# A change to a kernel

A Trainium2 kernel in Tile. Each change is traced through the code before it is run; then its result is given, and at the end why.

## The inputs

The reference program's inputs, by name, type and shape:

~~~text
L0_attn_x: float32 [4, 1024, 128]
L0_attn_Wz0: float32 [128, 128]
L0_attn_bz0: float32 [128]
L0_attn_Wh0: float32 [128, 128]
L0_attn_bh0: float32 [128]
L0_attn_Wz1: float32 [128, 128]
L0_attn_bz1: float32 [128]
L0_attn_Wh1: float32 [128, 128]
L0_attn_bh1: float32 [128]
L0_ffn_slot_init: float32 [64, 128]
L0_ffn_w1: float32 [256, 64]
L0_ffn_b1: float32 [64]
L0_ffn_w2: float32 [64, 64]
L0_ffn_b2: float32 [64]
L0_ffn_tau: float32 [1]
L0_ffn_Wih: float32 [384, 128]
L0_ffn_Whh: float32 [384, 128]
L0_ffn_bih: float32 [384]
L0_ffn_bhh: float32 [384]
L0_ffn_wq: float32 [128, 32]
L0_ffn_bq: float32 [32]
L0_ffn_wk: float32 [128, 32]
L0_ffn_bk: float32 [32]
L0_ffn_wv: float32 [128, 128]
L0_ffn_bv: float32 [128]
L0_ffn_ln_g: float32 [128]
L0_ffn_ln_b: float32 [128]
L0_ffn_wvp: float32 [128, 128]
L0_ffn_bvp: float32 [128]
L0_ffn_wo: float32 [128, 128]
L0_ffn_bo: float32 [128]
L1_attn_Wq: float32 [128, 128]
L1_attn_bq: float32 [128]
L1_attn_Wk: float32 [128, 128]
L1_attn_bk: float32 [128]
L1_attn_Wv: float32 [128, 128]
L1_attn_bv: float32 [128]
L1_attn_Wo: float32 [128, 128]
L1_attn_bo: float32 [128]
L1_attn_sample_idx: int32 [35]
L1_ffn_gate_w: float32 [2, 128]
L1_ffn_w1: float32 [2, 128, 512]
L1_ffn_b1: float32 [2, 512]
L1_ffn_w2: float32 [2, 512, 128]
L1_ffn_b2: float32 [2, 128]
L1_ffn_sw1: float32 [128, 512]
L1_ffn_sb1: float32 [512]
L1_ffn_sw2: float32 [512, 128]
L1_ffn_sb2: float32 [128]
L2_attn_Wq: float32 [128, 1024]
L2_attn_bq: float32 [1024]
L2_attn_Wk: float32 [128, 1024]
L2_attn_bk: float32 [1024]
L2_attn_Wv: float32 [128, 1024]
L2_attn_bv: float32 [1024]
L2_attn_Wo: float32 [1024, 128]
L2_attn_bo: float32 [128]
L2_ffn_router_w: float32 [8, 128]
L2_ffn_w13: float32 [8, 128, 512]
L2_ffn_w2: float32 [8, 256, 128]
L3_attn_norm_w: float32 [128]
L3_attn_skip_w: float32 [256, 128]
L3_attn_in_w: float32 [256, 128]
L3_attn_conv_w: float32 [256, 1, 4]
L3_attn_conv_b: float32 [256]
L3_attn_wd1: float32 [64, 256]
L3_attn_wd2: float32 [256, 64]
L3_attn_wd2_b: float32 [256]
L3_attn_wb: float32 [16, 256]
L3_attn_wc: float32 [16, 256]
L3_attn_A_log: float32 [256, 16]
L3_attn_W_D: float32 [256]
L3_attn_out_w: float32 [128, 256]
L3_ffn_Wr: float32 [128, 8]
L3_ffn_br: float32 [8]
L3_ffn_W1: float32 [8, 128, 512]
L3_ffn_b1: float32 [8, 512]
L3_ffn_W2: float32 [8, 512, 128]
L3_ffn_b2: float32 [8, 128]
~~~

## The kernel

This version passes the check below. Parts that the changes do not touch are left out, as marked.

~~~python
import math
from contextlib import ExitStack, nullcontext
from itertools import chain, islice
import numpy as np
import concourse.bass as bass
import concourse.tile as tile
from concourse import mybir
F32 = mybir.dt.float32
I32 = mybir.dt.int32
U32 = mybir.dt.uint32
AF = mybir.ActivationFunctionType
ALU = mybir.AluOpType
AX = mybir.AxisListType
B, T, D = 4, 1024, 128
P = 128
NC = T // P
EPS = 1e-5
NS, TOPK, DQ, DH = 64, 8, 32, 64
NH1, HD1, NU, NSAMP = 16, 8, 35, 35
HU = NH1 * NU
JR, NJ = 112, 5
HS = NSAMP + 1
HID1 = 512
NH2, HD2 = 16, 64
VW = HD2 + 1
# ... lines 26 to 30 left out
ND = DDELTA + 1 + 2 * NST
F3 = 512
TOP_P = 0.8
NEG = -3.0e38
SYNC = mybir.DependencyInfo(mybir.DependencyClass.Sync, mybir.DependencyReason.DATA)
def weave(*gens):
    gens = list(gens)
    while gens:
        for g in gens[:]:
            if next(g, gens) is gens:
                gens.remove(g)
class Net:
    def __init__(self, ctx, tc, io):
        self.tc, self.nc, self.io = tc, tc.nc, io
        nc = self.nc
        self.const = ctx.enter_context(tc.tile_pool(name="const", bufs=1))
        self.sm = ctx.enter_context(tc.tile_pool(name="small", bufs=2))
        c = self.const
        self.xN = [c.tile([P, NC, D], F32, name=f"xN{b}") for b in range(B)]
        self.xT = [c.tile([P, T], F32, name=f"xT{b}") for b in range(B)]
# ... lines 51 to 60 left out
        self.ones = c.tile([P, P], F32, name="ones")
        nc.vector.memset(self.ones, 1.0)
    def banks(self, **tags):
        ctx = ExitStack()
        self.psq = {
            t: ctx.enter_context(
                self.tc.tile_pool(name=f"ps_{t}", bufs=n, space=bass.MemoryType.PSUM)
            )
            for t, n in tags.items()
        }
        return ctx
    def bank(self, tag):
        return lambda shape, name: self.psb(tag, shape, name)
    def load(self, name, shape, pool=None, tag=None, eng=None):
        pool = pool or self.const
        t = pool.tile(shape, F32, name=f"sb_{name}", tag=tag or f"sb_{name}")
        src = self.io[name]
        (eng or self.nc.sync).dma_start(out=t, in_=src)
        return t
    def col(self, name, n=P, i=0):
        o = COLS[name][0] + i
        return self.cols[0:n, o : o + 1]
    def psb(self, tag, shape, name):
        free = int(np.prod(shape[1:]))
        p, o = self.psq[tag], 0
        if isinstance(p, tuple):
            p, o = p
        else:
            p = p.tile([P, 512], F32, name=name, tag=tag)
        v = p[0 : shape[0], o : o + free]
        if len(shape) == 3:
            v = v.rearrange("p (a b) -> p a b", b=shape[2])
        return v
    def mm(self, out, lhsT, rhs, start=True, stop=True):
        return self.nc.tensor.matmul(out=out, lhsT=lhsT, rhs=rhs, start=start, stop=stop)
    def tr(self, out, in_):
        n = in_.shape[0]
        self.nc.tensor.transpose(out, in_, self.ident[0:n, 0:n])
    def to_features(self, src, b, c0, g, ps=None):
        for c1 in range(0, g, 4):
            n = min(4, g - c1)
            pt = ps([P, n, P], "pt")
            for c in range(n):
                self.tr(pt[:, c, :], src[:, c1 + c, :])
            o = (c0 + c1) * P
            self.nc.scalar.copy(
                self.xT[b][:, o : o + n * P], pt.rearrange("p a b -> p (a b)")
            )
    def rsqrt(self, x, out, y, t):
        v = self.nc.vector
        i32 = mybir.dt.int32
        v.tensor_scalar(
            y.bitcast(i32), x.bitcast(i32), -0.5, float(0x5F375A86), ALU.mult, ALU.add
        )
        for k in range(3):
            v.tensor_mul(t, y, y)
            v.scalar_tensor_tensor(t, t, -0.5, x, ALU.mult, ALU.mult)
            v.scalar_tensor_tensor(out if k == 2 else y, t, 1.5, y, ALU.add, ALU.mult)
    def norm(self, *a, **k):
        for f in self.norm_parts(*a, **k):
            pass
    def norm_parts(self, pool, r, b, c0, g, last=False, ps=None, act=False, slow=False, rows=True):
        nc = self.nc
        st = self.sm.tile([P, g, 6], F32, name="ln_st")
        mv = ps([P, g, 2], "pmv") if act and "ff" in self.psq else self.sm.tile([P, g, 2], F32, name="ln_mv")
        for c in range(g):
            nc.vector.bn_stats(st[:, c, :], r[:, c, :])
        for c in range(g):
            nc.vector.bn_aggr(mv[:, c, :], st[:, c, :])
        if slow:
            yield
        rs = self.sm.tile([P, g], F32, name="ln_rs")
        sd = self.sm.tile([P, g], F32, name="ln_sd")
        sy = self.sm.tile([P, g], F32, name="ln_sy")
        st = self.sm.tile([P, g], F32, name="ln_t")
        nc.vector.tensor_single_scalar(sd, mv[:, :, 1], EPS, ALU.add)
        self.rsqrt(sd, rs, sy, st)
        if act:
            nm = self.sm.tile([P, g], F32, name="ln_nm")
            nc.vector.scalar_tensor_tensor(nm, mv[:, :, 0], -1.0, rs, ALU.mult, ALU.mult)
        if slow:
            yield
        for c in range(g):
            x = self.xN[b][:, c0 + c, :]
            if act:
                nc.scalar.activation(
                    x, r[:, c, :], AF.Identity, bias=nm[:, c : c + 1], scale=rs[:, c : c + 1]
                )
            else:
                nc.vector.tensor_scalar(
                    x, r[:, c, :], mv[:, c, 0:1], rs[:, c : c + 1], ALU.subtract, ALU.mult
                )
        x = self.xN[b][:, c0 : c0 + g, :]
        if last:
            nc.sync.dma_start(
                out=self.io["out"][b, c0 * P : (c0 + g) * P, :].rearrange(
                    "(c p) d -> p c d", p=P
                ),
                in_=x,
            )
        elif rows:
            yield
            if slow:
                yield
            self.to_features(x, b, c0, g, ps)
    def l0_load(self, pool):
        def ld(name, *shape):
            return self.load(name, list(shape), pool)
        return dict(
            w1=ld("w_slot1", P, 2, DH),
            w2=ld("w_slot2", DH + 1, NS),
            wg=ld("w_gru", P, 2, 3 * D),
            wa=ld("w_slota", P, 2 * DQ + 3 * D),
            rows=ld("slot_rows", NS, 3, D),
        )
    def l0_gru(self, b, ps, w, nb, wp):
# ... lines 177 to 180 left out
        for ly in range(2):
            hv = wp.tile([P, T], F32, name="gru_h", bufs=8)
            for h in range(2):
# ... lines 184 to 186 left out
                g = wp.tile([P, 512], F32, name="gru_g")
                nc.scalar.activation(g, ph, AF.Sigmoid, bias=self.col(f"bh{ly}"))
                nc.vector.scalar_tensor_tensor(
                    g, ph, nb[:, 2 + ly : 3 + ly], g, ALU.add, ALU.max
# ... lines 191 to 193 left out
                z = wp.tile([P, 512], F32, name="gru_z")
                nc.scalar.activation(z, pz, AF.Sigmoid, bias=self.col(f"bz{ly}"))
                a = wp.tile([P, 512], F32, name="gru_a")
                nc.scalar.activation(a, pz, AF.Sigmoid, bias=nb[:, ly : ly + 1], scale=-1.0)
                yield
                nc.gpsimd.tensor_mul(z, z, g)
                yield
                nc.vector.tensor_tensor_scan(
                    hv[:, s], a, z, hv[:, 511:512] if h else 0.5, ALU.mult, ALU.add
                )
                yield
            src = hv
        r = wp.tile([P, T], F32, name="gru_h", bufs=8).rearrange("p (c d) -> p c d", d=D)
        for h in range(2):
            c1 = 4 * h
            pt = ps([P, 4, P], "pt")
# ... lines 210 to 212 left out
            yield
            yield from self.norm_parts(wp, r[:, c1 : c1 + 4, :], b, c1, 4, ps=ps, act=True)
            yield
    def l0_slots(self, W, sp):
        nc = self.nc
        slots = sp.tile([P, NS], F32, name="slots")
        nc.sync.dma_start(out=slots, in_=self.io["slotT"])
        s2 = sp.tile([P, 2, NS], F32, name="slots2")
        nc.vector.tensor_copy(s2, slots[:, None, :].to_broadcast([P, 2, NS]))
        smean = sp.tile([P, 1], F32, name="smean")
        nc.vector.reduce_sum(smean, slots, AX.X)
        nc.vector.tensor_scalar_mul(smean, smean, 1.0 / NS)
        pb = self.psb("g0", [DH, 1], "pb")
        self.mm(pb, W["w1"][:, 1, :], smean)
        hb = sp.tile([DH, 1], F32, name="hb")
        nc.vector.tensor_add(hb, pb, self.col("s_b1", DH))
        rt = sp.tile([P, 1], F32, name="rt")
        nc.vector.tensor_scalar_mul(rt, self.col("tau"), -1.0)
        nc.vector.tensor_max(rt, rt, self.col("tau"))
        nc.vector.tensor_scalar_add(rt, rt, 0.1)
        nc.vector.reciprocal(rt, rt)
        brz = sp.tile([P, 3], F32, name="brz")
        for i in range(3):
# ... lines 236 to 239 left out
        W["alT"] = [sp.tile([NS + 1, T], F32, name=f"alT{b}") for b in range(B)]
        for b in range(B):
            nc.gpsimd.memset(W["alT"][b][NS : NS + 1, :], 1.0)
        W["siT"] = [sp.tile([P, 2, NS], F32, name=f"siT{i}") for i in range(2)]
        W["svo"] = [sp.tile([NS + 1, 2, D], F32, name=f"svo{i}") for i in range(2)]
        for i in range(2):
            nc.sync.dma_start(out=W["svo"][i][NS : NS + 1], in_=self.io["s_bo2"])
    def l0_route(self, b, ps, W, wp):
        nc, alT = self.nc, W["alT"][b]
        hT = wp.tile([DH + 1, T], F32, name="hT")
        nc.gpsimd.memset(hT[DH : DH + 1, :], 1.0)
        for h in range(2):
            s = slice(h * 512, h * 512 + 512)
            ph = ps([DH, 512], "ph")
            self.mm(ph, W["w1"][:, 0, :], self.xT[b][:, s])
            nc.scalar.activation(hT[0:DH, s], ph, AF.Gelu, bias=W["hb"])
        yield
        pl = ps([P, NC, NS], "pl")
        for k in range(NC):
            self.mm(pl[:, k, :], hT[:, k * P : (k + 1) * P], W["w2"])
        lg = wp.tile([P, NC, NS], F32, name="lg")
        nc.scalar.copy(lg, pl)
        top = wp.tile([P, NC, 8], F32, name="top")
        rep = wp.tile([P, NC, NS], F32, name="rep")
# ... lines 264 to 266 left out
        ex = wp.tile([P, NC, NS], F32, name="ex")
# ... lines 268 to 270 left out
        nc.vector.tensor_tensor(rep, rep, pl, ALU.not_equal)
        nc.scalar.activation(ex, ex, AF.Exp, scale=W["rt"])
        yield
        nc.vector.tensor_mul(ex, ex, rep)
        es = wp.tile([P, NC], F32, name="es")
        nc.vector.reduce_sum(es, ex, AX.X)
        nc.vector.reciprocal(es, es)
        al = wp.tile([P, NC, NS], F32, name="al")
        nc.gpsimd.tensor_mul(al, ex, es[:, :, None].to_broadcast([P, NC, NS]))
        yield
        dn = wp.tile([NS, 2], F32, name="dn2")
        for h in range(2):
            pt = ps([NS, 4, P], "pt")
# ... lines 284 to 295 left out
        rd = wp.tile([NS, 1], F32, name="rd")
        nc.vector.tensor_scalar(rd, dn[:, 0:1], dn[:, 1:2], 1e-8, ALU.add, ALU.add)
        nc.vector.reciprocal(rd, rd)
        si = wp.tile([NS, D], F32, name="si")
        nc.vector.tensor_scalar_mul(si, psi, rd)
        pt = ps([P, NS], "pt")
# ... lines 302 to 304 left out
    def l0_update(self, i, ps, W, wp):
        nc = self.nc
        N, BS = 2, 2 * NS
# ... lines 308 to 313 left out
        for j in range(2):
# ... lines 315 to 318 left out
            g = wp.tile([P, BS], F32, name=f"gate{j}")
# ... lines 320 to 327 left out
        nn = wp.tile([P, BS], F32, name="nn")
# ... lines 329 to 332 left out
        nc.scalar.activation(nn, nn, AF.Tanh, bias=self.col("bih", i=2))
        yield
        sn = wp.tile([P, N, NS], F32, name="sn")
# ... lines 336 to 341 left out
        for w, nm in ((wq, "s_bq"), (wk, "s_bk")):
            pq = ps([DQ, BS], "pq")
            self.mm(pq, w, snf)
            t = wp.tile([DQ, N, NS], F32, name=f"t_{nm}")
# ... lines 346 to 349 left out
        v = wp.tile([NS, N, D], F32, name="sv")
# ... lines 351 to 358 left out
        mx = wp.tile([NS, N], F32, name="smx")
        nc.vector.reduce_max(mx, psc, AX.X)
        at = wp.tile([NS, N, NS], F32, name="sat")
# ... lines 362 to 364 left out
        nc.scalar.activation(at, at, AF.Exp, scale=DQ**-0.5)
# ... lines 366 to 372 left out
        att = wp.tile([NS, N, NS], F32, name="satT")
        nc.vector.tensor_copy(att, pat)
        yield
        py = ps([NS, N, D], "py")
# ... lines 377 to 379 left out
        y = wp.tile([NS, N, D], F32, name="sy")
        nc.vector.tensor_copy(y, py)
        st = wp.tile([NS, N, 6], F32, name="sst")
        mv = wp.tile([NS, N, 2], F32, name="smv")
# ... lines 384 to 387 left out
        sd = wp.tile([NS, N], F32, name="ssd")
        sy = wp.tile([NS, N], F32, name="ssy")
        sq = wp.tile([NS, N], F32, name="ssq")
# ... lines 391 to 402 left out
        yT = wp.tile([P, BS], F32, name="syT")
# ... lines 404 to 407 left out
        svT = wp.tile([P, N, NS], F32, name="svT")
# ... lines 409 to 417 left out
    def l0_read(self, b, ps, W, wp, xd):
        nc = self.nc
        for h in range(2):
            r = wp.tile([P, 4, D], F32, name="slot_r")
# ... lines 422 to 437 left out
    def l1_load(self, cp):
        nc = self.nc
        w = self.load("w_sp", [P, 4, D], cp)
        c = dict(
            w=[w[:, i, :] for i in range(4)],
            bo=cp.tile([P, 1, D], F32, name="sp_bo"),
# ... lines 444 to 446 left out
            kT=[cp.tile([P, T], F32, name=f"kT{b}") for b in range(B)],
            mall=[cp.tile([P, NC, 2, NH1], F32, name=f"mall{i}") for i in range(2)],
            ix=[cp.tile([JR, 2, NJ], I32, name=f"ix{b}") for b in range(B)],
        )
        nc.sync.dma_start(out=c["bo"][:, 0, :], in_=self.io["sp_bo"].to_broadcast([P, D]))
        ii = cp.tile([P, NSAMP], I32, name="sidx_i")
        nc.sync.dma_start(out=ii, in_=self.io["sample_idx"].to_broadcast([P, NSAMP]))
        idx = cp.tile([P, NSAMP], F32, name="sidx")
        nc.vector.tensor_copy(idx, ii)
        wrap = cp.tile([P, NSAMP], F32, name="swrap")
        nc.vector.tensor_scalar(wrap, idx, 0.0, float(T), ALU.is_lt, ALU.mult)
        nc.vector.tensor_add(idx, idx, wrap)
        posi = cp.tile([P, NC], I32, name="posi")
        nc.gpsimd.iota(posi, pattern=[[P, NC]], base=0, channel_multiplier=1)
        pos = cp.tile([P, NC], F32, name="pos")
        nc.vector.tensor_copy(pos, posi)
        c["oh"] = cp.tile([P, NC, NSAMP], F32, name="onehot")
# ... lines 464 to 470 left out
    def l1_measure(self, b, ps, c, qp):
# ... lines 472 to 476 left out
        xs = qp.tile([P, NSAMP], F32, name="xs")
# ... lines 478 to 481 left out
        km = qp.tile([P, 1], F32, name="km")
        nc.vector.reduce_sum(km, pk[:, 0, :], AX.X)
        nc.vector.tensor_scalar_mul(km, km, -1.0 / NSAMP)
        kb = qp.tile([P, 8, NSAMP], F32, name="kb")
# ... lines 486 to 494 left out
        qT = qp.tile([P, T], F32, name="qT")
# ... lines 496 to 517 left out
    def l1_choose(self, i, ps, c, qp, ds):
        nc, BH = self.nc, 2 * NH1
        mall = c["mall"][i].rearrange("p k b h -> p k (b h)")
        mT = qp.tile([BH, T], F32, name="mT")
        for k0 in range(0, NC, 4):
            pt = ps([BH, 4, P], "pt")
# ... lines 524 to 527 left out
        iu = qp.tile([BH, 40], U32, name="iu")
        for j in range(0, NU, 8):
            t8 = qp.tile([BH, 8], F32, name="t8")
# ... lines 531 to 535 left out
        f = qp.tile([BH, 2, NU], F32, name="idf")
# ... lines 537 to 540 left out
        ii = qp.tile([BH, 2, NU], I32, name="idi")
# ... lines 542 to 550 left out
    def l1_values(self, b, ps, c, wp, orows):
        nc, wv = self.nc, c["w"][2]
        vN = wp.tile([P, NC, D], F32, name="vN")
        xm = wp.tile([P, 1], F32, name="xm")
        nc.vector.reduce_sum(xm, self.xT[b], AX.X)
        nc.vector.tensor_scalar_mul(xm, xm, 1.0 / T)
        xmb = wp.tile([P, P], F32, name="xmb")
# ... lines 558 to 560 left out
        vmr = wp.tile([P, 1, D], F32, name="vmr")
# ... lines 562 to 575 left out
    def l1_chosen(self, b, ps, c, wp, xd):
        nc = self.nc
        scale = HD1**-0.5
        wq, _, _, wo = c["w"]
        ix, kT = c["ix"][b], c["kT"][b]
        xg = wp.tile([JR, NJ, D], F32, name="xgs")
# ... lines 582 to 589 left out
        xsel = wp.tile([P, NJ, JR], F32, name="xsel")
        for j0, n in ((0, 3), (3, 2)):
            pt = ps([P, n, JR], "pt")
# ... lines 593 to 597 left out
        qs = wp.tile([P, NH1, NU], F32, name="qs")
# ... lines 599 to 617 left out
        for j in range(NJ):
            js = slice(j * JR, (j + 1) * JR)
            sc = []
            mx = wp.tile([JR, 2], F32, name="smx1")
# ... lines 622 to 626 left out
            nm = wp.tile([JR, 1], F32, name="snm1")
            nc.vector.tensor_scalar(nm, mx[:, 0:1], mx[:, 1:2], -scale, ALU.max, ALU.mult)
            e = wp.tile([JR, T], F32, name="esc", bufs=3)
            sm = wp.tile([JR, 2], F32, name="ssum")
# ... lines 631 to 640 left out
            rs = wp.tile([JR, 1], F32, name="srs")
            nc.vector.tensor_add(rs, sm[:, 0:1], sm[:, 1:2])
            nc.vector.reciprocal(rs, rs)
            eT = wp.tile([P, NC, JR], F32, name="eT", bufs=3)
            for k0 in range(0, NC, 4):
                pt = ps([P, 4, JR], "pt")
# ... lines 647 to 659 left out
            o4 = wp.tile([JR, 4, HD1], F32, name="o4")
# ... lines 661 to 663 left out
            o8 = wp.tile([JR, HD1], F32, name="o8", bufs=4)
# ... lines 665 to 677 left out
    def l1_project(self, b, ps, c, wp):
        nc, wo = self.nc, c["w"][3]
        v = c["v"][b]
        oL = wp.tile([P, NC, D], F32, name="oL")
# ... lines 682 to 684 left out
        for q in v["put"]:
            self.tc.add_manual_dep(i, q.name, SYNC, reason="any row may be in the tile")
        r = wp.tile([P, NC, D], F32, name="sp_r")
        nc.gpsimd.tensor_add(r, self.xN[b], c["bo"].to_broadcast([P, NC, D]))
        yield
        oT = wp.tile([P, T], F32, name="oT")
        for h in range(2):
            s = slice(4 * h, 4 * h + 4)
            pt = ps([P, 4, P], "pt")
# ... lines 694 to 710 left out
    def l1_ffn_load(self, pool):
        w = pool.tile([P, 3, HID1 + 4 * D], F32, name="wD")
        self.nc.sync.dma_start(out=w, in_=self.io["wD"])
        return w
    def l1_gate(self, cp):
        nc = self.nc
        g = self.load("gate_bc", [P, 2, P], cp)
        self.gd = cp.tile([P, P], F32, name="gate_d")
        nc.vector.tensor_sub(self.gd, g[:, 1, :], g[:, 0, :])
        self.bo1 = cp.tile([P, 1], F32, name="bo_sum")
        nc.vector.tensor_add(self.bo1, self.col("f_b2"), self.col("f_b2", i=1))
        nc.vector.tensor_add(self.bo1, self.bo1, self.col("f_sb2"))
    def l1_ffn(self, b, ps, pso, w, wp):
        nc = self.nc
        NK = HID1 // P
        for h in range(2):
            r = wp.tile([P, 4, D], F32, name="ff_r")
# ... lines 728 to 730 left out
            x1 = wp.tile([P, 512], F32, name="x1")
            nc.vector.scalar_tensor_tensor(x1, pg, 0.0, x, ALU.is_gt, ALU.mult)
            x0 = wp.tile([P, 512], F32, name="x0")
            nc.vector.scalar_tensor_tensor(x0, pg, 0.0, x, ALU.is_le, ALU.mult)
            po = None
            for f, xin in enumerate((x, x0, x1)):
                hs = []
                for k in range(NK):
                    ph = ps([P, 512], "ph")
                    self.mm(ph, w[:, f, k * P : (k + 1) * P], xin)
                    ht = wp.tile([P, 512], F32, name="ht", bufs=8)
# ... lines 742 to 757 left out
            yT = wp.tile([P, 512], F32, name="yT")
            nc.scalar.activation(yT, po, AF.Identity, bias=self.bo1)
            pt = ps([P, 4, P], "pt")
# ... lines 761 to 765 left out
            yield
    def relu(self, out, in_, bias, k):
        if k % 2:
            self.nc.vector.tensor_scalar(out, in_, bias, 0.0, ALU.add, ALU.max)
        else:
            self.nc.scalar.activation(out, in_, AF.Relu, bias=bias)
    def front(self, ctx, w0, W, d, dp):
        tc = self.tc
        names = lambda n, s: [dp.tile(s, F32, name=f"{n}{b}", bufs=1) for b in range(B)]
        xd, orows = names("xd", [T, D]), names("orows", [T, D])
        ds = [dp.tile([2, 2, HU], I32, name=f"ds{i}", bufs=1) for i in range(2)]
        nb = self.const.tile([P, 4], F32, name="nbz")
# ... lines 778 to 780 left out
        with ExitStack() as right:
            with ExitStack() as left:
                sp = left.enter_context(tc.tile_pool(name="slot1", bufs=1))
                wp = left.enter_context(tc.tile_pool(name="slot2", bufs=2))
                with self.banks(g0=2, g1=2, g2=2, g3=2), tc.tile_pool(name="gru", bufs=4) as gp:
# ... lines 786 to 791 left out
                cp = right.enter_context(tc.tile_pool(name="spc", bufs=1, side="right"))
                qp = right.enter_context(tc.tile_pool(name="spq", bufs=2, side="right"))
# ... lines 794 to 806 left out
            sp = right.enter_context(tc.tile_pool(name="sp2", bufs=2, side="right"))
# ... lines 808 to 817 left out
            fp = ctx.enter_context(tc.tile_pool(name="ff1", bufs=2))
# ... lines 819 to 825 left out
    def l2_attn_load(self, cp):
        w = cp.tile([P, 4 * FK2], F32, name="wE")
        self.nc.sync.dma_start(out=w, in_=self.io["wE"])
        self.c2 = dict(
# ... lines 830 to 835 left out
            bv=cp.tile([P, FK2], F32, name="bv_bc"),
            bo=cp.tile([P, 1, D], F32, name="bo_bc"),
# ... lines 838 to 840 left out
    def l2_attn(self, load, dispatch, moe):
        nc, tc = self.nc, self.tc
        NQ = 2
        with ExitStack() as ctx:
            wp = ctx.enter_context(tc.tile_pool(name="cos", bufs=2))
# ... lines 846 to 853 left out
            for t, n in dict(pj=2, po0=1, po1=1, pr=1).items():
                self.psq[t] = ctx.enter_context(
                    tc.tile_pool(name=f"ps_{t}", bufs=n, space=bass.MemoryType.PSUM)
                )
            two = ctx.enter_context(
                tc.tile_pool(name="ps_two", bufs=1, space=bass.MemoryType.PSUM)
            )
            for t in (("pa0", "m0"), ("pa1", "m1"), ("kp", "mo")):
                v = two.tile([P, 512], F32, name="_".join(t))
# ... lines 863 to 869 left out
            def early(moe):
                if "done" not in self.m2["st"][1]:
                    for k in range(1):
                        next(moe)
            ctx.enter_context(tc.manual_schedule(engines={mybir.EngineType.PE}))
            for t in range(-2, n + 4):
# ... lines 876 to 897 left out
                if 0 <= t < n:
                    self.l2_out(units[t])
                    if t % NP2 == NP2 - 1:
                        Q = units[t]["Q"]
# ... lines 902 to 910 left out
    def l2_tiles(self, Q, prev):
        wp = self.c2["wp"]
        Q["st"] = wp.tile([P, NP2, 2, 2 * VW], F32, name="state")
        Q["next"] = None
        if prev is not None and prev["b"] == Q["b"]:
            prev["next"] = Q["st"]
        Q["o"] = wp.tile([P, 2, FK2], F32, name="co")
        Q["v"] = [wp.tile([P, NH2, 2, VW], F32, name="cv2", bufs=4) for c in range(2)]
        if Q["q"] % 2 == 0:
            Q["r"] = wp.tile([P, 4, D], F32, name="cr")
        else:
            Q["r"] = prev["r"]
    def l2_values(self, Q):
        nc, c2 = self.nc, self.c2
        wp = c2["wp"]
        for c in range(2):
            v1 = wp.tile([P, NH2, VW], F32, name="cv1")
# ... lines 928 to 951 left out
    def l2_project(self, u):
        nc, c2 = self.nc, self.c2
        hp = u["hp"]
        p = self.psb("pj", [P, 2, 2 * P], "pqk")
        for i, nm in enumerate(("q", "k")):
            self.mm(p[:, i, :], c2[f"w{nm}"][:, hp * P : (hp + 1) * P], u["Q"]["x"])
        for i, nm in enumerate(("q", "k")):
            u[nm] = c2["wp"].tile([P, 2 * P], F32, name=f"r_{nm}", bufs=4)
            self.beat = nc.scalar.activation(
                u[nm], p[:, i, :], AF.Relu, bias=self.col(f"c_b{nm}", i=hp)
            ).ins
    def l2_keys(self, u):
        last = 2 if u["Q"]["next"] is not None else 1
        pk = self.psb("kp", [P, 2, P], "pkt")
        for c in range(last):
            self.tr(pk[:, c, :], u["k"][:, c * P : (c + 1) * P])
        u["kN"] = self.c2["wp"].tile([P, 2, P], F32, name="kN")
        self.nc.scalar.copy(u["kN"][:, 0:last, :], pk[:, 0:last, :])
    HALF = (slice(0, HD2), slice(HD2, P))
    def l2_sums(self, u):
        nc, Q, hp = self.nc, u["Q"], u["hp"]
        st, nst = Q["st"], Q["next"]
# ... lines 974 to 988 left out
    def l2_scores(self, u):
# ... lines 990 to 996 left out
        u["a"] = self.c2["wp"].tile([P, 2, 2, P], F32, name="a")
# ... lines 998 to 1030 left out
    def l2_out(self, u):
        nc, Q, hp, wp = self.nc, u["Q"], u["hp"], self.c2["wp"]
        trig, po = self.c2["trig"], u["po"]
        num = wp.tile([P, 2, 2, VW], F32, name="num")
        for i in range(2):
            for c in range(2):
                k = Q["c0"] + c
                t = wp.tile([P, VW], F32, name="nsin", bufs=4)
# ... lines 1039 to 1044 left out
        dn = wp.tile([P, 2, 2, 1], F32, name="dn")
# ... lines 1046 to 1052 left out
    def l2_project_out(self, Q):
# ... lines 1054 to 1060 left out
        for c in range(2):
            for k0 in range(0, FK2 // P, 4):
                oT = c2["wp"].tile([P, 4, P], F32, name="coT")
# ... lines 1064 to 1081 left out
    def router(self, wp, b, w, bias=None, ps=None, c0=0, n=NC):
        nc = self.nc
        tile = lambda i, *m: wp.tile([P, n, *m], F32, name=f"rt_{i}")
# ... lines 1085 to 1098 left out
        m = wp.tile([P, n], F32, name="rt_m")
# ... lines 1100 to 1122 left out
    def l2_ffn_load(self):
        self.jle = self.load("c_jle", [P, NE, NE])
        self.wmr = self.load("m_router", [P, NE])
    def l2_rows(self, keep, md, dp):
# ... lines 1127 to 1137 left out
        zero = md.tile([P, D], F32, name="zero", tag="cmt")
        nc.vector.memset(zero, 0.0)
        for st in self.m2["st"]:
            st["rows"] = dp.tile([NT2 * P, D], F32, name=f"xrows{st['b']}", bufs=1)
# ... lines 1142 to 1145 left out
    def prefix(self, wp, t, n, name):
        nc = self.nc
        k = 1
        while k < n:
            u = wp.tile(list(t.shape), F32, name=f"{name}{k}")
            nc.vector.tensor_copy(u[:, 0:k, :], t[:, 0:k, :])
            nc.vector.tensor_add(u[:, k:n, :], t[:, k:n, :], t[:, 0 : n - k, :])
            t, k = u, 2 * k
        return t
    def l2_dispatch(self, b):
        nc, m2 = self.nc, self.m2
        wp, st = m2["md"], m2["st"][b]
# ... lines 1158 to 1161 left out
        sel = wp.tile([P, NC, NE], F32, name="sel2")
# ... lines 1163 to 1168 left out
        cnt = wp.tile([P, 2, NC, NE], F32, name="cnt")
        nc.vector.tensor_copy(cnt.rearrange("p i c e -> p i (c e)"), pp)
        before, tot = cnt[:, 0], cnt[:, 1]
        yield
        inc = self.prefix(wp, tot, NC, "inc")
        cmp = wp.tile([P, NE, NC], F32, name="cmp")
# ... lines 1175 to 1180 left out
        nt = wp.tile([P, NE, 1], F32, name="nt")
        nc.vector.reduce_sum(nt[:, :, 0], cmp, AX.X)
        end = self.prefix(wp, nt, NE, "tend")
        base = wp.tile([P, NE], F32, name="base")
        nc.vector.tensor_sub(base, end[:, :, 0], nt[:, :, 0])
        yield
        off = wp.tile([P, NC, NE], F32, name="off")
# ... lines 1188 to 1197 left out
        cmt = wp.tile([P, NT2, NE], F32, name="cmt")
# ... lines 1199 to 1204 left out
        et = wp.tile([P, NT2], F32, name="et")
        nc.vector.reduce_sum(et, cmt, AX.X)
        st["eti"] = m2["keep"].tile([P, NT2], I32, name="eti", bufs=4)
# ... lines 1208 to 1210 left out
        sm = wp.tile([P, NC], F32, name="sm2")
        st["dest"], st["wts"] = [], []
        for k in range(2):
            s = wp.tile([P, NC, NE], F32, name=f"ch{k}")
            nc.vector.tensor_single_scalar(s, rank, k + 1.0, ALU.is_equal)
            m = wp.tile([P, NC, NE], F32, name="chm")
            nc.vector.tensor_mul(m, s, off)
            d = wp.tile([P, NC], F32, name="chd")
            nc.vector.reduce_sum(d, m, AX.X)
            di = m2["keep"].tile([P, NC], I32, name=f"di{k}", bufs=4)
# ... lines 1221 to 1223 left out
            v = m2["keep"].tile([P, NC], F32, name=f"wt{k}", bufs=4)
# ... lines 1225 to 1232 left out
        for c in range(NC):
            for k in range(2):
# ... lines 1235 to 1245 left out
                self.tc.add_manual_dep(i, self.beat.name, SYNC, reason="spread out")
# ... lines 1247 to 1249 left out
        st["out"] = m2["dp"].tile([NT2 * P, D], F32, name="yrows")
# ... lines 1251 to 1283 left out
    def l2_load_rows(self, u, units, i, wp):
        j, n, st = u["j"], u["n"], u["st"]
        xg = wp.tile([P, 4, D], F32, name="xg", bufs=2)
        i = self.nc.sync.dma_start(
            out=xg[:, 0:n, :],
            in_=st["rows"][j * P : (j + n) * P, :].rearrange("(j p) d -> p j d", p=P),
        ).ins
        for q in st["put"]:
            self.tc.add_manual_dep(i, q.name, SYNC, reason="any row may be in the tile")
        u["xg"] = xg
    def l2_weights(self, u, wp):
        nc, m2 = self.nc, self.m2
        with self.tc.issue_after(m2["wl"][-2]) if len(m2["wl"]) > 1 else nullcontext():
            e = nc.sync.value_load(
                u["st"]["eti"][0:1, u["j"] : u["j"] + 1], min_val=0, max_val=(NE - 1) * WF2
            )
        u["w"] = wp.tile([P, WF2], F32, name="wx", bufs=4)
        m2["wl"].append(
            nc.sync.dma_start(
                out=u["w"], in_=self.io["wF"].rearrange("p e f -> p (e f)")[:, bass.ds(e, WF2)]
            ).ins
        )
    def l2_load_tile(self, u, units, i, wp):
        j, n = u["j"], u["n"]
        if j % 4 == 0:
            pt = self.psb(self.mtags["t"], [P, n, P], "pt")
            for k in range(n):
                self.tr(pt[:, k, :], u["xg"][:, k, :])
            u["xT"] = wp.tile([P, 4, P], F32, name="xgT")
            self.nc.scalar.copy(u["xT"][:, 0:n, :], pt)
        else:
            u["xT"] = units[i - 1]["xT"]
    def l2_hidden(self, u, wp):
# ... lines 1317 to 1319 left out
        sg = wp.tile([P, 2, P], F32, name="sg")
        u["h"] = wp.tile([P, I2], F32, name="mh")
# ... lines 1322 to 1336 left out
    def l2_expert_out(self, u, units, i, wp):
        j, n = u["j"], u["n"]
        py = self.psb(self.mtags["o"], [P, D], "py")
        for k in range(2):
            self.mm(
# ... lines 1342 to 1347 left out
        u["ys"] = ys = wp.tile([P, 4, D], F32, name="ys") if j % 4 == 0 else units[i - 1]["ys"]
# ... lines 1349 to 1356 left out
    def l2_combine(self, st, wp):
        nc, b = self.nc, st["b"]
        yg = {}
        def gather(h, c):
            if c == 0:
                yg[h] = wp.tile([P, 2, 4, D], F32, name="yg", bufs=1)
# ... lines 1363 to 1372 left out
        for h in range(2):
# ... lines 1374 to 1378 left out
            for c in range(4):
                i = 4 * h + c
                for k in range(2):
                    nc.scalar.activation(
                        y[:, k, c, :], y[:, k, c, :], AF.Copy, scale=st["wts"][k][:, i : i + 1]
                    )
                yield
            acc = wp.tile([P, 4, D], F32, name="m_acc", bufs=1)
            nc.vector.tensor_add(acc, y[:, 0], self.xN[b][:, 4 * h : 4 * h + 4, :])
            nc.vector.tensor_add(acc, acc, y[:, 1])
            yield
            yield from self.norm_parts(wp, acc, b, 4 * h, 4, ps=self.bank("ff"), act=True, slow=True, rows=False)
        st["done"] = True
    def l3_load(self):
        return dict(
            wskip=self.load("s_in", [P, 2, E3]),
            we=self.load("s_e", [P, 2, ND + D]),
            wd2=self.load("s_d2", [DDELTA + 1, E3]),
            br=self.load_row("h_br", NE),
            wr=self.load("h_router", [P, NE]),
            b2=self.load("h_b2", [NE, D]),
        )
    def load_row(self, name, n):
        t = self.const.tile([P, n], F32, name=f"sb_{name}")
        self.nc.sync.dma_start(out=t, in_=self.io[name].to_broadcast([P, n]))
        return t
    def l3(self, w3, moe, fp):
        nc, tc, c = self.nc, self.tc, self.const
        aneg = c.tile([P, 2 * NST], F32, name="aneg")
        o = COLS["A_log"][0]
        nc.scalar.activation(aneg, self.cols[:, o : o + 2 * NST], AF.Exp)
        nc.vector.tensor_scalar_mul(aneg, aneg, -1.0)
        o, n = COLS["conv_w"][0], 2 * KCONV + 2
        cw = c.tile([P, n], F32, name="cw")
        nc.vector.tensor_scalar_mul(cw, self.cols[:, o : o + n], 0.5)
        c3 = self.c3
        neg1 = c.tile([P, 1], F32, name="neg1")
        nc.vector.memset(neg1, -1.0)
        c3.update(w3, aneg=aneg, cw=cw, neg1=neg1)
        halves = [dict(b=b, h=h) for b in range(B) for h in range(2)]
        for i, u in enumerate(halves):
            u["prev"] = halves[i - 1] if u["h"] else None
        while "done" not in self.m2["st"][0]:
            next(moe)
        for f in self.l3_prepare(halves[0]):
            next(moe)
        work = self.l3_experts(fp)
        c3["todo"] = []
        end = iter(())
        for i, u in enumerate(halves):
            nxt = iter(())
            if i + 1 < len(halves):
                if halves[i + 1]["h"] == 0:
                    while "done" not in self.m2["st"][halves[i + 1]["b"]]:
                        next(moe)
                nxt = self.l3_prepare(halves[i + 1])
            for f in self.l3_scan(u):
                next(end, None)
                next(nxt, None)
                busy = next(moe, moe) is not moe
                if i == 0:
                    for k in range(1):
                        next(moe, None)
                for k in range(3 if busy else 4):
                    next(work)
                for v in c3["todo"]:
                    v["age"] += 1
            for f in chain(end, nxt):
                pass
            end = chain(self.l3_sum(u), self.l3_finish(u))
        for f in end:
            next(work)
        c3["all"] = True
        for f in work:
            pass
    def l3_experts(self, fp):
        c3 = self.c3
        heads, self.wh = [], {}
        def others():
            while len(heads) < 2 and c3["todo"] and ("all" in c3 or c3["todo"][0]["age"] > 3):
                heads.append((c3["todo"].pop(0), []))
            return heads[1:]
        i = 0
        while True:
            others()
            if "all" in c3 and c3["banks"]:
                c3["banks"].close()
                c3["banks"] = None
                c3["ctx"].enter_context(self.banks(ff=8))
            if heads:
                u = heads[0]
                if not u[1]:
                    yield from self.l3_ffn_head(*u, fp)
                yield from self.l3_ffn(*u, i, fp, others)
                heads.pop(0)
                i += NE
            elif "all" in c3:
                return
            else:
                yield
    def l3_weights(self, i, wp):
        if i < 2 * B * NE:
            self.wh[i] = w = wp.tile([P, F3 + 4 * D], F32, name="wh", bufs=3)
            self.nc.sync.dma_start(out=w, in_=self.io["wH"][:, i % NE, :])
    def l3_pools(self, ctx):
        tc = self.tc
        sp = ctx.enter_context(tc.tile_pool(name="ssm", bufs=1))
        wp = ctx.enter_context(tc.tile_pool(name="ssm2", bufs=2))
        dp = ctx.enter_context(
            tc.tile_pool(name="ssmd", bufs=2, space=bass.MemoryType.DRAM)
        )
        banks = ctx.enter_context(self.banks(y0=1, y1=1, da=2, ff=4))
        self.mtags = dict(t="ff", h=("ff",), o="ff")
        self.c3 = dict(sp=sp, wp=wp, dp=dp, ctx=ctx, banks=banks)
    def l3_prepare(self, u):
        nc, c3, b, h = self.nc, self.c3, u["b"], u["h"]
        sp, wp, dp = c3["sp"], c3["wp"], c3["dp"]
        wdb = c3["we"][:, :, 0:ND]
        sq = sp.tile([P, 4, D], F32, name="sq3", tag="s1")
        ms = wp.tile([P, 4], F32, name="ms3")
        for k in range(4):
            nc.scalar.activation(
                sq[:, k, :], self.xN[b][:, 4 * h + k, :], AF.Square, accum_out=ms[:, k : k + 1]
            )
        yield
        my = wp.tile([P, 4], F32, name="my3")
        mt = wp.tile([P, 4], F32, name="mt3")
        nc.vector.tensor_scalar(ms, ms, 1.0 / D, EPS, ALU.mult, ALU.add)
        self.rsqrt(ms, ms, my, mt)
        for k in range(4):
            nc.scalar.activation(
                sq[:, k, :], self.xN[b][:, 4 * h + k, :], AF.Copy, scale=ms[:, k : k + 1]
            )
        yield
        pt = self.psb("ff", [P, 4, P], "pt")
        for k in range(4):
            self.tr(pt[:, k, :], sq[:, k, :])
        xnT = wp.tile([P, 512], F32, name="xnT")
        nc.scalar.activation(
            xnT, pt.rearrange("p a b -> p (a b)"), AF.Copy, scale=self.col("norm_w")
        )
        yield
        K1 = KCONV - 1
        tail = wp.tile([P, 2, K1], F32, name="tail") if h == 0 else u["prev"]["tail"]
        u["tail"] = tail
        xs = wp.tile([P, 2, 512], F32, name="xs3")
        for ec in range(2):
            p = self.psb("ff", [P, 512], "pxe")
            self.mm(p, c3["wskip"][:, 1, ec * P : (ec + 1) * P], xnT)
            xc = sp.tile([P, 512], F32, name="xc", tag="s1")
            i = 2 * KCONV + ec
            w = [c3["cw"][:, j : j + 1] for j in range(ec * KCONV, (ec + 1) * KCONV)]
            bias = c3["cw"][:, i : i + 1]
            o = K1 if h else 0
            nc.vector.tensor_scalar(xc[:, o:], p[:, o:], w[K1], bias, ALU.mult, ALU.add)
            if h:
                nc.vector.scalar_tensor_tensor(
# ... lines 1536 to 1541 left out
            if h == 0:
                nc.vector.tensor_scalar(
                    tail[:, ec, :], p[:, 512 - K1 :], w[0], bias, ALU.mult, ALU.add
                )
                for d in range(K1 - 1, 0, -1):
# ... lines 1547 to 1554 left out
        db = sp.tile([ND, 512], F32, name="db1", tag="s2")
        rows = dp.tile([2 * NST, 512], F32, name="rows")
        p = self.psb("ff", [ND, 512], "pdb")
        for ec in range(2):
            self.mm(p, wdb[:, ec, :], xs[:, ec, :], ec == 0, ec == 1)
        nc.scalar.activation(db, p, AF.Identity, bias=self.col("one64", ND))
        nc.sync.dma_start(out=rows, in_=db[DDELTA + 1 : ND, :])
        yield
        dl = wp.tile([P, 2, 512], F32, name="dl")
        ud = wp.tile([P, 2, 512], F32, name="ud")
        us = sp.tile([P, 2, 512], F32, name="sp_u")
        v = sp.tile([P, 2, 512], F32, name="sp_w")
        p2 = []
        for ec in range(2):
            p2.append(self.psb("ff", [P, 512], f"pd{ec}"))
            self.mm(p2[ec], c3["wd2"][:, ec * P : (ec + 1) * P], db[0 : DDELTA + 1, :])
            nc.scalar.activation(us[:, ec, :], p2[ec], AF.Abs)
            nc.vector.tensor_single_scalar(dl[:, ec, :], p2[ec], 0.0, ALU.max)
        nc.scalar.activation(us, us, AF.Exp, scale=-1.0)
        nc.scalar.activation(v, us, AF.Identity, bias=self.ones[:, 0:1])
        for ec in range(2):
            nc.scalar.activation(p2[ec], v[:, ec, :], AF.Identity, bias=c3["neg1"])
        nc.scalar.activation(v, v, AF.Ln)
        yield
# ... lines 1579 to 1586 left out
    def l3_scan(self, u):
        nc, c3, b, h = self.nc, self.c3, u["b"], u["h"]
        sp, wp, aneg = c3["sp"], c3["wp"], c3["aneg"]
        wout = c3["we"][:, :, ND:]
        xnT, xs, dl, ud, rows = (u[k] for k in ("xnT", "xs", "dl", "ud", "rows"))
        carry = wp.tile([P, 2, NST], F32, name="carry") if h == 0 else u["prev"]["carry"]
# ... lines 1593 to 1595 left out
        def add(n, hc):
            if not py:
                py.extend(self.psb(f"y{ec}", [P, 512], f"pys{ec}") for ec in range(2))
                u["first"] = n
            for ec in range(2):
                self.mm(py[ec], self.ident, hc[:, ec, :], n == u["first"], n == NST - 1)
        u["add"] = add
        for n in range(NST):
            bc = []
            for i, nm in enumerate(("bn", "cn")):
                t = wp.tile([P, 1, 512], F32, name=nm, bufs=4)
# ... lines 1607 to 1611 left out
            db = wp.tile([P, 2, 512], F32, name="db", bufs=4)
            nc.gpsimd.tensor_mul(db, ud, bc[0])
            for ec in range(2):
                j = ec * NST + n
                da = self.psb("da", [P, 512], "da")
                nc.scalar.activation(da, dl[:, ec, :], AF.Exp, scale=aneg[:, j : j + 1])
                nc.vector.tensor_tensor_scan(
                    db[:, ec, :],
                    da,
                    db[:, ec, :],
                    carry[:, ec, n : n + 1] if h else 0.0,
                    ALU.mult,
                    ALU.add,
# ... lines 1625 to 1627 left out
            hc = wp.tile([P, 2, 512], F32, name="hc", bufs=4)
            nc.gpsimd.tensor_mul(hc, db, bc[1])
            if n % 2 and b > 0:
                hc0 = sums.pop()[1]
                nc.gpsimd.dma_start(out=hc0, in_=hc, accum_op=ALU.add)
                sums.append((n, hc0, n + 2))
            else:
                sums.append((n, hc, n + 2))
            for k in range(2):
                if sums and sums[0][2] <= n:
                    add(*sums.pop(0)[0:2])
            yield
    def l3_sum(self, u):
        while u["sums"]:
            u["add"](*u["sums"].pop(0)[0:2])
            if u["sums"]:
                yield
        for ec in range(2):
            x = u["xs"][:, ec, :]
            self.nc.vector.scalar_tensor_tensor(
                x, x, self.col("W_D", i=ec), u["py"][ec], ALU.mult, ALU.add
            )
    def l3_finish(self, u):
        nc, c3, b, h = self.nc, self.c3, u["b"], u["h"]
        sp, wp = c3["sp"], c3["wp"]
        ff = lambda s, n: self.psb("ff", s, n)
        wout = c3["we"][:, :, ND:]
        yt = u["xs"]
        for ec in range(2):
            p = ff([P, 512], "psk")
            self.mm(p, c3["wskip"][:, 0, ec * P : (ec + 1) * P], u["xnT"])
            t = sp.tile([P, 512], F32, name="th")
            nc.scalar.activation(t, p, AF.Tanh, scale=0.5)
            nc.vector.scalar_tensor_tensor(p, t, 1.0, p, ALU.add, ALU.mult)
            nc.vector.scalar_tensor_tensor(
                yt[:, ec, :], yt[:, ec, :], 0.5, p, ALU.mult, ALU.mult
            )
            yield
        po = ff([P, 4, D], "po")
        for k in range(4):
            for ec in range(2):
# ... lines 1669 to 1675 left out
        r = sp.tile([P, 4, D], F32, name="ss_r", tag="s2")
# ... lines 1677 to 1689 left out
        u["gt"] = sp.tile([P, n, NE], F32, name="gt", bufs=8)
# ... lines 1691 to 1693 left out
    def l3_ffn_head(self, u, head, wp):
        nc, c3, h = self.nc, self.c3, u["h"]
        ff = lambda s, n: self.psb("ff", s, n)
        acc = wp.tile([P, 4, D], F32, name="h_acc")
# ... lines 1698 to 1701 left out
        gT = wp.tile([NE, 4, P], F32, name="gT", bufs=1)
# ... lines 1703 to 1709 left out
    def l3_ffn(self, u, head, i0, wp, others):
        nc, c3, b, h, gt, acc = self.nc, self.c3, u["b"], u["h"], u["gt"], head[0]
        ff = lambda s, n: self.psb("ff", s, n)
        NK = F3 // P
        x = self.xT[b][:, h * 512 : h * 512 + 512]
        ahead = None
        for e in range(NE):
# ... lines 1717 to 1722 left out
            for k in range(NK):
                ph = ff([P, 512], "ph")
                self.mm(ph, w[:, k * P : (k + 1) * P], x)
                ht = wp.tile([P, 512], F32, name="hh", bufs=6)
# ... lines 1727 to 1759 left out
_COLS = [
# ... lines 1761 to 1770 left out
COLS, NCOLS = {}, 0
# ... lines 1772 to 1792 left out
    def parts(w):
        return w.reshape(-1, P, w.shape[-1]).transpose(1, 0, 2)
# ... lines 1795 to 1880 left out
def program(tc, io):
    with ExitStack() as ctx:
        n = Net(ctx, tc, io)
        wd, w0 = ExitStack(), ExitStack()
        wdp = wd.enter_context(tc.tile_pool(name="wd", bufs=1))
        W = n.l0_load(w0.enter_context(tc.tile_pool(name="w0", bufs=1)))
        d = n.l1_ffn_load(wdp)
        dp = ctx.enter_context(
            tc.tile_pool(name="rows", bufs=2, space=bass.MemoryType.DRAM)
        )
        with ExitStack() as ff:
            last = n.front(ff, w0, W, d, dp)
            keep = ctx.enter_context(tc.tile_pool(name="moek", bufs=1, side="right"))
            mt = ctx.enter_context(tc.tile_pool(name="moet", bufs=2, side="right"))
            w2 = ExitStack()
            n.l2_attn_load(w2.enter_context(tc.tile_pool(name="w2", bufs=1, side="right")))
# ... lines 1897 to 1899 left out
        def load():
            n.l2_ffn_load()
            later.update(n.l3_load())
            n.l2_rows(keep, md, dp)
        moe = n.l2_ffn(mt)
        with w2:
            md = w2.enter_context(tc.tile_pool(name="moed", bufs=1, side="right"))
            n.l2_attn(load, n.l2_dispatch, moe)
        n.l3_pools(ctx)
        fp = ctx.enter_context(tc.tile_pool(name="top", bufs=2, side="right"))
        n.l3(later, moe, fp)
def kernel(**inputs):
# ... lines 1912 to 1915 left out
    io = {
        k: nc.dram_tensor(f"in_{k}", v.shape, mybir.dt.from_np(v.dtype), kind="ExternalInput").ap()
        for k, v in arrays.items()
    }
    io["out"] = nc.dram_tensor("out_0", (B, T, D), F32, kind="ExternalOutput").ap()
# ... lines 1921 to 1925 left out
~~~

## The check

Each version is built for the chip and then run in the instruction-level simulator with its race detector on. The run must end, and the outputs must be finite and agree with the reference within bounds. A version can fail by a data race, a semaphore race, a deadlock, NaN or inf, wrong values, a read of memory that it has not written, or a refusal by the build. The simulator fills memory that was never written with NaN and refuses most reads of bytes that still belong to an earlier tile. Tile gives a tile its slot at its first write; tiles of one tag take their slots in the order in which the code first writes them, while other ready work may be reordered; a deadlock over slots is found when the kernel is built.

## Change 1, to the kernel above

~~~diff
--- before.py
+++ after.py
@@ -122,7 +122,14 @@
     def norm_parts(self, pool, r, b, c0, g, last=False, ps=None, act=False, slow=False, rows=True):
         nc = self.nc
         st = self.sm.tile([P, g, 6], F32, name="ln_st")
-        mv = ps([P, g, 2], "pmv") if act and "ff" in self.psq else self.sm.tile([P, g, 2], F32, name="ln_mv")
+        if act and "ff" in self.psq:
+            mv = ps([P, 4, g], "pmv")
+            sy, t = mv[:, 2, :], mv[:, 3, :]
+            mv = mv[:, 0:2, :].rearrange("p k g -> p g k")
+        else:
+            mv = self.sm.tile([P, g, 2], F32, name="ln_mv")
+            sy = self.sm.tile([P, g], F32, name="ln_sy")
+            t = self.sm.tile([P, g], F32, name="ln_t")
         for c in range(g):
             nc.vector.bn_stats(st[:, c, :], r[:, c, :])
         for c in range(g):
@@ -131,10 +138,8 @@
             yield
         rs = self.sm.tile([P, g], F32, name="ln_rs")
         sd = self.sm.tile([P, g], F32, name="ln_sd")
-        sy = self.sm.tile([P, g], F32, name="ln_sy")
-        st = self.sm.tile([P, g], F32, name="ln_t")
         nc.vector.tensor_single_scalar(sd, mv[:, :, 1], EPS, ALU.add)
-        self.rsqrt(sd, rs, sy, st)
+        self.rsqrt(sd, rs, sy, t)
         if act:
             nm = self.sm.tile([P, g], F32, name="ln_nm")
             nc.vector.scalar_tensor_tensor(nm, mv[:, :, 0], -1.0, rs, ALU.mult, ALU.mult)
@@ -1501,16 +1506,14 @@
                 sq[:, k, :], self.xN[b][:, 4 * h + k, :], AF.Square, accum_out=ms[:, k : k + 1]
             )
         yield
-        my = wp.tile([P, 4], F32, name="my3")
-        mt = wp.tile([P, 4], F32, name="mt3")
+        pt = self.psb("ff", [P, 4, P], "pt")
         nc.vector.tensor_scalar(ms, ms, 1.0 / D, EPS, ALU.mult, ALU.add)
-        self.rsqrt(ms, ms, my, mt)
+        self.rsqrt(ms, ms, pt[:, 0, 0:4], pt[:, 0, 4:8])
         for k in range(4):
             nc.scalar.activation(
                 sq[:, k, :], self.xN[b][:, 4 * h + k, :], AF.Copy, scale=ms[:, k : k + 1]
             )
         yield
-        pt = self.psb("ff", [P, 4, P], "pt")
         for k in range(4):
             self.tr(pt[:, k, :], sq[:, k, :])
         xnT = wp.tile([P, 512], F32, name="xnT")
~~~

### Trace

1. The diff, hunk by hunk.
 - Hunk 1 (`norm_parts`, top): with `act` and an "ff" tag, one PSUM tile `pmv` of shape [P, 4, g] holds rows 0-1 as `mv` (viewed as [P, g, 2]), row 2 as `sy` and row 3 as `t`. Otherwise `ln_mv`, `ln_sy` and `ln_t` come from `self.sm`.
 - Hunk 2 (`norm_parts`, middle): the later `ln_sy` and `ln_t` allocations go, and `self.rsqrt(sd, rs, sy, t)` takes the new names.
 - Hunk 3 (`l3_prepare`): SBUF tiles `my3` and `mt3` go. `pt` (tag "ff") is taken two segments earlier, and `pt[:, 0, 0:4]` and `pt[:, 0, 4:8]` become the scratch of `rsqrt`.

2. Shape of the new `pmv`. `psb` takes free = 4*g, which is 16 for g = 4, so `p[0:128, 0:16]` is viewed as "p (a b) -> p a b" with b = g. Row 0 is columns 0-3, row 1 is 4-7, row 2 is 8-11 and row 3 is 12-15. The view `mv[:, 0:2, :].rearrange("p k g -> p g k")` has step 1 over g and step 4 over k. `bn_aggr(mv[:, c, :], ...)` therefore writes columns c and c+4, mean and variance: 0 and 4 for c = 0, 3 and 7 for c = 3. `mv[:, :, 1]` reads columns 4-7 and `mv[:, :, 0]` reads columns 0-3. All are fp32, 64 bytes of a 2 KiB bank, written before being read. The layout is consistent.

3. Names. Does the old `st` rebinding matter? The passing code rebound `st` to `ln_t` after `bn_aggr` had used the statistics tile; now `st` remains the statistics tile, and `rsqrt` gets `t`. No later printed line in `norm_parts` reads `st` or `t`. In the SBUF branch `ln_sy` and `ln_t` are still first written inside `rsqrt`, after `sd`, so the order of first writes within each tag is unchanged.

4. Who takes the PSUM branch? `l0_gru` runs under `self.banks(g0=2, g1=2, g2=2, g3=2)`, which replaces `self.psq`, so "ff" is absent and SBUF scratch is kept there. `l2_combine` passes `ps=self.bank("ff"), act=True, slow=True`, and `l3_pools` makes `ff=4`, so combines run after that point take the PSUM branch. `l3_prepare` has no condition: its `rsqrt` always uses PSUM scratch.

5. The operands of `rsqrt`, line by line, with the l3 arguments x = out = `ms` (SBUF), y = `pt[:, 0, 0:4]` and t = `pt[:, 0, 4:8]` (PSUM).
 - `v.tensor_scalar(y.bitcast(i32), x.bitcast(i32), -0.5, ...)`: input SBUF, output PSUM, int32. A 4-byte write to PSUM is legal for VectorE.
 - `v.tensor_mul(t, y, y)`: both tensor inputs are y, and y is in PSUM.
 - `v.scalar_tensor_tensor(t, t, -0.5, x, ...)`: in0 is PSUM and in1 is SBUF, so one PSUM tensor input.
 - `v.scalar_tensor_tensor(out if k == 2 else y, t, 1.5, y, ...)`: in0 is t and in1 is y, both PSUM.
 Is two PSUM inputs legal? The Trainium skill's PSUM page says that a VectorE instruction may take at most one tensor input from PSUM, and that with two the chip reads the second as zeros and gives no error. Its exemptions are pointer scalars and the inputs of two match pairs; 1.5 and -0.5 are immediates, and neither instruction is a match pair. The same operand named twice is still two tensor inputs: `tensor_mul` is a two-source op with its second stream on the second input.
 The rule is broken twice per Newton step, in k = 0, 1 and 2: six times per call.

6. The passing version never met this in `rsqrt`: `my3`, `mt3`, `ln_sy` and `ln_t` were SBUF tiles, so every input was SBUF. Other printed users of PSUM operands have one: `tensor_tensor(rep, rep, pl, ...)` has SBUF `rep`; `scalar_tensor_tensor(p, t, 1.0, p, ...)` in `l3_finish` has SBUF `th`; `scalar_tensor_tensor(x, x, self.col("W_D", i=ec), u["py"][ec], ...)` has SBUF x. None of these shows the builder accepting a pair.

7. What follows if the build lets it through with the chip's behaviour? At k = 0 `t = y * 0 = 0`, then t = -0.5 * 0 * x = 0, and y = (0 + 1.5) * 0 = 0, since in1 reads as zero. At k = 1 and k = 2 the values stay 0, so `ms` is 0. Then `sq` is the row times 0, and `xnT` is 0 for every l3 half. The values would be finite and wrong, not NaN. If the simulator instead read both inputs, the numbers would equal the old ones, because only the storage moved. The printed lines do not settle which of these the builder does; an illegal operand is normally met at the build.

8. The moved `pt` in `l3_prepare`. Does the longer hold of an "ff" bank starve? Its first write is the `tensor_scalar` in `rsqrt`, and its last read is the `xnT` activation one yield later. One yield is now inside its life. The hold ends through ScalarE copies, TensorE transposes and one ScalarE read; the copies use `sq` and `ms`, neither of which needs another ff bank. `l3_ffn` and the unit body around its bank use are partly left out, so the count of live ff tiles cannot be formed.

9. Does the transpose into `pt[:, 0, :]` clash with the scratch? It overwrites columns 0-7 after VectorE's last read of them. `self.tr(pt[:, 0, :], sq[:, 0, :])` depends on `sq`, hence on `ms`, and Tile also orders accesses within one tile across engines. A transpose overwrites, so VectorE's bytes do not accumulate. No race appears.

10. Does `pmv` live longer in `norm_parts`? Its last readers, `nm` and `rsqrt`, both fall before the second slow yield, as with the old `mv` read. The bank is released at the same segment.

11. Weighing. The layout, names and ordering close, and the bank lifetimes likely do. The two-PSUM-input instructions do not: `tensor_mul(t, y, y)` and the last `scalar_tensor_tensor` occur on every schedule. The first place this can surface is the build, before any value is computed. The forecast is a refusal of the operand pair; if the build is silent, wrong values with `ms` = 0 come next, and a pass is possible only if neither the build nor the simulator holds the rule.

Verdict before the run: the build refuses it (chance of passing: 17 in 100).

### Result

The version was refused by the build.

~~~text
AssertionError: tensor_tensor: in0 and in1 cannot both be in PSUM; an instruction reads at most one non-scalar input from PSUM (copy one to SBUF first)
  line 1913, in program: n.l3(later, moe, fp)
  line 1428, in l3: for f in self.l3_prepare(halves[0]):
  line 1511, in l3_prepare: self.rsqrt(ms, ms, pt[:, 0, 0:4], pt[:, 0, 4:8])
  line 116, in rsqrt: v.tensor_mul(t, y, y)
~~~

## Trying a fix

Step 5 found this fault: the assertion stops line 116, `v.tensor_mul(t, y, y)`, on `pt[:, 0, 0:4]` as both inputs, called from line 1511. A repair must put `y` in SBUF; `t` may remain in PSUM. The `pmv` branch of `norm_parts` has the same slip.

~~~diff
--- before.py
+++ after.py
@@ -124,6 +124,7 @@
         st = self.sm.tile([P, g, 6], F32, name="ln_st")
         if act and "ff" in self.psq:
-            mv = ps([P, 4, g], "pmv")
-            sy, t = mv[:, 2, :], mv[:, 3, :]
+            mv = ps([P, 3, g], "pmv")
+            sy = self.sm.tile([P, g], F32, name="ln_sy")
+            t = mv[:, 2, :]
             mv = mv[:, 0:2, :].rearrange("p k g -> p g k")
         else:
@@ -1509,5 +1510,6 @@
         pt = self.psb("ff", [P, 4, P], "pt")
         nc.vector.tensor_scalar(ms, ms, 1.0 / D, EPS, ALU.mult, ALU.add)
-        self.rsqrt(ms, ms, pt[:, 0, 0:4], pt[:, 0, 4:8])
+        my = wp.tile([P, 4], F32, name="my3")
+        self.rsqrt(ms, ms, my, pt[:, 0, 0:4])
         for k in range(4):
             nc.scalar.activation(
~~~

With `y` and `x` in SBUF, `tensor_mul` reads no PSUM tensor and each `scalar_tensor_tensor` reads only `t` there. `my3` and `ln_sy` had room in the passing version. Three risks remain: the strided `bn_aggr` output in `pmv`, which the first failure may have hidden; the longer hold of one of four "ff" banks; and transposes over VectorE scratch. All look sound from the printed lines, so a pass is likely. Chance of passing: 85 in 100.

The patched version passed the check.

The run confirms that, for the check, the patch cures the fault; it was not run on a chip. The cause's "must put `y` in SBUF" is too strong: the message offers a copy of one input. Given up is the part of the change that put `sy` and `my3` in PSUM; `t` stays there. One run tried both hunks, so neither is proven alone. No printed line shows another place to mend.

## Why change 1 failed

The rule that decides is the builder's: a VectorE instruction may read at most one non-scalar input from PSUM. The Trainium skill's PSUM page sets the same limit, and naming one operand twice does not escape it. The `rsqrt` lines themselves are unchanged from the passing kernel, where `my3`, `mt3`, `ln_sy` and `ln_t` in SBUF protected them.

On a chip. The build refuses this version, so no program exists and nothing reaches a chip.

The trace in hindsight. One detail of step 1 is false: `pt` moves across a single yield, so it is taken one segment earlier, not two, as step 8's "One yield is now inside its life" has it. Step 5 decided the case, and its count of six holds. The result settles step 7's doubt: the builder refuses the pair. It also shows that no `norm_parts` call with PSUM scratch had reached its `rsqrt` before the call in `l3_prepare(halves[0])`, which fits step 4. The zeros of step 7 were not run. The patched version keeps the early `pt` and the row layout of `pmv`, so its pass agrees with steps 2 and 8 to 10 for that version. Step 8 left its bank count open because lines are left out; step 9's "A transpose overwrites" rests on the unprinted default of `nc.tensor.transpose`.

To carry over. When a change moves scratch from SBUF to PSUM, go through every VectorE instruction of each helper that receives it and count the tensor inputs in PSUM, counting an operand named twice as two.
